# A change to a kernel

A Trainium2 kernel in raw Bass. Each change is traced through the code before it is run; then its result is given, and at the end why.

## The inputs

From the reference program:

~~~python
kernel_name = 'mk_conv_preact_d1_conv_nchw128_r4_928f8c'
_drawn_inputs = setup_inputs
def setup_inputs(seed: int=0):
    np.random.seed(seed)
    _w = jnp.asarray
    def _rec_inputs():
        import jax
        import jax.numpy as jnp
        _gk = jax.random.key(seed)
        x = -7.109e-05 + 0.9999 * jax.random.normal(jax.random.fold_in(_gk, 1), (8, 32, 64, 64), jnp.float32)
        return x
    x = _rec_inputs()
    def _L0_conv_setup():
        import jax, jax.numpy as jnp
        import numpy as np
        B, C, H, W = (8, 32, 64, 64)
        KERNELS = [1, 3, 5]
        def _dwconv(x, w, k):
            return jax.lax.conv_general_dilated(x, w, window_strides=(1, 1), padding=[(k // 2, k // 2), (k // 2, k // 2)], dimension_numbers=('NCHW', 'OIHW', 'NCHW'), feature_group_count=x.shape[1])
        key = jax.random.key(seed)
        ks = jax.random.split(key, 5)
        x = jax.random.normal(ks[0], (B, C, H, W), jnp.float32)
        w1 = jax.random.normal(ks[1], (4 * C, 1, 1, 1), jnp.float32) * 0.2
        w3 = jax.random.normal(ks[2], (4 * C, 1, 3, 3), jnp.float32) * 0.1
        w5 = jax.random.normal(ks[3], (4 * C, 1, 5, 5), jnp.float32) * 0.05
        w_proj = jax.random.normal(ks[4], (4 * C, 12 * C, 1, 1), jnp.float32) * 0.02
        return {'x': x, 'w1': w1, 'w3': w3, 'w5': w5, 'w_proj': w_proj}
    _L0_conv_all = _L0_conv_setup()
    _L0_conv_in = {k: v for k, v in _L0_conv_all.items() if k in ('w1', 'w3', 'w5', 'w_proj')}
    del _L0_conv_all
    return {'x': x, 'L0_conv_w1': _L0_conv_in['w1'], 'L0_conv_w3': _L0_conv_in['w3'], 'L0_conv_w5': _L0_conv_in['w5'], 'L0_conv_w_proj': _L0_conv_in['w_proj']}
def setup_inputs(seed=0):
    import zlib
    import numpy as np
    out = dict(_drawn_inputs(seed))
    spreads = {}
    factors = {}
    for name, (base, spread) in spreads.items():
        noise = np.random.default_rng([zlib.crc32(name.encode()), seed]).standard_normal(out[name].shape)
        drawn = base * np.exp(spread * noise) if base else spread * noise
        out[name] = jnp.asarray(drawn.astype(out[name].dtype))
    for name, factor in factors.items():
        out[name] = (out[name] * factor).astype(out[name].dtype)
    return out
~~~

## The kernel

This version passes the check below.

~~~python
from contextlib import ExitStack
import concourse.bass as bass
from concourse import mybir
ALU = mybir.AluOpType
ACT = mybir.ActivationFunctionType
F32 = mybir.dt.float32
F32R = mybir.dt.float32r
B, C, H, W = 8, 32, 64, 64
PH, PW = H // 2, W // 2
P = 4 * C
HALF = P // 2
PAIRS = B // 2
EPS = 1e-5
BANK_ROWS = 512 // PW
BANKS = PH // BANK_ROWS
PITCH = PW + 2
G_ROWS = PH + 4
G_SIZE = G_ROWS * PITCH + 4
S_SIZE = PH * PITCH + 4
INNER = [(0, 0)] + [(dy, dx) for dy in (-1, 0, 1) for dx in (-1, 0, 1) if (dy, dx) != (0, 0)]
RING = [(dy, dx) for dy in range(-2, 3) for dx in range(-2, 3) if max(abs(dy), abs(dx)) == 2]
EXTRA = [(1, 2), (-1, 2), (1, -2)]
EXTRA_OF = {0: EXTRA}
POOL_TAPS = [(0, 2), (-2, -2), (-2, 2), (2, -2), (2, 2), (-2, -1), (2, 1)]
POOL_N = [5, 5, 5, 6, 6, 6, 6, 6]
POOL_OF = [POOL_TAPS[:n] for n in POOL_N]
DVE_FIRST = (0, -2)
DVE_OF = [[DVE_FIRST] + [t for t in RING if t not in POOL_OF[b] + EXTRA_OF.get(b, []) + [DVE_FIRST]]
          for b in range(B)]
PE_TAPS = INNER + EXTRA
N_INNER, N_PE = len(INNER), len(PE_TAPS)
N_PROD = [len(taps) - 1 for taps in POOL_OF]
PROD_SIZE = max((PH - abs(dy)) * (PW - abs(dx)) for taps in POOL_OF for dy, dx in taps[1:])
LATE = (0, 1)
ADD_X_AT = [(4, 2), (6, 2), (7, 4)]
N_PADS = 7
PRODS = 10
TOP = BANK_ROWS + 1
WARM = (2, 2)
SUMS = 3
SLOTS = 4
def products_before(b):
    return sum(N_PROD[:b])
def steps_before(b):
    return sum(len(DVE_OF[n]) - 1 for n in range(b))
def w5_col(tap):
    return (tap[0] + 2) * 5 + tap[1] + 2
W3_AT, W1_AT = 25, 34
N_COEF = 35
def w3_col(tap):
    return W3_AT + (tap[0] + 1) * 3 + tap[1] + 1
def span(d, lo, hi):
    return max(lo, -d), min(hi, PH - d)
def build(nc, x, w1, w3, w5, wp, out):
    with ExitStack() as ctx:
        def sb(name, shape, dt):
            return ctx.enter_context(nc.sbuf_tensor(name, shape, dt))
        def ps(name, shape):
            return ctx.enter_context(nc.psum_tensor(name, shape, F32))
        def sem(name):
            return ctx.enter_context(nc.semaphore(name))
        X = sb("X", [P, PAIRS, PH, W], F32)
        Y = sb("Y", [P, 2, PH, PW, 2], F32)
        G = sb("G", [P, SLOTS, G_SIZE], F32)
        HI = sb("HI", [P, SLOTS, S_SIZE], F32R)
        LO = sb("LO", [P, SLOTS, S_SIZE], F32R)
        RING_SUM = sb("RING_SUM", [P, SUMS, PH, PW], F32)
        PROD = sb("PROD", [P, PRODS, PROD_SIZE], F32)
        F = sb("F", [P, 2, PH * PW], F32)
        wp_sb = sb("wp_sb", [P, 3 * P], F32)
        w_sb = sb("w_sb", [P, N_COEF], F32)
        coef = sb("coef", [P, N_COEF], F32)
        wpT = sb("wpT", [P, 3, P], F32)
        weff = sb("weff", [P, N_PE, P], F32)
        whi = sb("whi", [P, N_PE, P], F32R)
        wlo = sb("wlo", [P, N_PE, P], F32R)
        ident = sb("ident", [P, P], F32)
        ident_ph = sb("ident_ph", [P, P], F32)
        wp_ph = sb("wp_ph", [P, 3, P], F32)
        avg = sb("avg", [P, P], F32)
        mhalf = sb("mhalf", [P, PAIRS], F32)
        st = sb("st", [P, PAIRS, 4, 6], F32)
        agg = sb("agg", [P, PAIRS, 2], F32)
        dev = sb("dev", [P, PAIRS], F32)
        dev2 = sb("dev2", [P, PAIRS], F32)
        vare = sb("vare", [P, PAIRS], F32)
        rstd = sb("rstd", [P, PAIRS], F32)
        nbias = sb("nbias", [P, PAIRS], F32)
        YP = ps("YP", [P, 2, PH * PW])
        ACC = ps("ACC", [P, PH, PW])
        WT_PS = ps("WT_PS", [P, 512])
        SMALL = ps("SMALL", [P, 512])
        COEF_PS = SMALL[:, 0:N_COEF]
        COMB = [bank[:, 40:40 + 2 * PAIRS].rearrange("p (t s) -> p t s", s=2) for bank in (SMALL, SMALL, WT_PS, WT_PS)]
        x_loaded = [sem(f"x_loaded{t}") for t in range(PAIRS)]
        x_top = sem("x_top")
        wp_loaded, w_loaded = sem("wp_loaded"), sem("w_loaded")
        const_step, pads_zero = sem("const_step"), sem("pads_zero")
        permuted, g_top, hi_top = sem("permuted"), sem("g_top"), sem("hi_top")
        wt_ready, coef_ready = sem("wt_ready"), sem("coef_ready")
        wpT_ready, coef_copied = sem("wpT_ready"), sem("coef_copied")
        w5_scaled, weff_step = sem("w5_scaled"), sem("weff_step")
        whi_ready, wlo_ready, extra_ready = sem("whi_ready"), sem("wlo_ready"), sem("extra_ready")
        extra_low_ready = sem("extra_low_ready")
        bn_done, agg_done, comb_done = sem("bn_done"), sem("agg_done"), sem("comb_done")
        stat_step, rstd_done, stats_ready = sem("stat_step"), sem("rstd_done"), sem("stats_ready")
        stat_step_in = sem("stat_step_in")
        g_ready, hi_ready = sem("g_ready"), sem("hi_ready")
        neg_ready = sem("neg_ready")
        lo_ready = [sem(f"lo_ready{b}") for b in range(B)]
        first_prod, prod_ready, prod_added = sem("first_prod"), sem("prod_ready"), sem("prod_added")
        acc_step, late_done, f_ready = sem("acc_step"), sem("late_done"), sem("f_ready")
        last_bank = sem("last_bank")
        inner_done, conv_done, y_copied = sem("inner_done"), sem("conv_done"), sem("y_copied")
        half_added, last_added, stored = sem("half_added"), sem("last_added"), sem("stored")
        row_added = [sem(f"row_added{t}") for t in range(PAIRS - 1)]
        def image(tile, b, at, rows):
            size = rows * PITCH
            return tile[:, b % SLOTS, at:at + size].rearrange("p (r c) -> p r c", c=PITCH)
        def g_image(b, r0=0, r1=PH):
            return image(G, b, (2 + r0) * PITCH, r1 - r0)[:, :, 2:PITCH]
        def g_tap(b, tap, full=False):
            dy, dx = tap
            v = image(G, b, (2 + dy) * PITCH + 2 + dx, PH)[:, :, 0:PW]
            (r0, r1), (c0, c1) = ((0, PH), (0, PW)) if full else (span(dy, 0, PH), span(dx, 0, PW))
            return v[:, r0:r1, c0:c1]
        def part(tile, tap):
            (r0, r1), (c0, c1) = span(tap[0], 0, PH), span(tap[1], 0, PW)
            return tile[:, r0:r1, c0:c1]
        def prod(b, k):
            (r0, r1), (c0, c1) = span(POOL_OF[b][k + 1][0], 0, PH), span(POOL_OF[b][k + 1][1], 0, PW)
            return PROD[:, (products_before(b) + k) % PRODS, 0:(r1 - r0) * (c1 - c0)].rearrange("p (r c) -> p r c", c=c1 - c0)
        def s_image(tile, b, r0=0, r1=PH):
            return image(tile, b, r0 * PITCH, r1 - r0)[:, :, 2:PITCH]
        def of5(tap):
            return coef[:, w5_col(tap):w5_col(tap) + 1]
        block = ctx.enter_context(nc.Block())
        def load_x(eng, t, s, r0, r1):
            for par in range(2):
                for i in range(2):
                    p0 = HALF * par + C * i
                    src = x[2 * t + par].rearrange("c (h i) w -> i c h w", i=2)[i]
                    eng.dma_start(X[p0:p0 + C, t, r0:r1, :], src[:, r0:r1, :]).then_inc(s, 16)
        @block.sync
        def _(sp):
            load_x(sp, 0, x_top, 0, PH // 2)
            load_x(sp, 0, x_loaded[0], PH // 2, PH)
            for t in range(1, PAIRS):
                load_x(sp, t, x_loaded[t], 0, PH)
            def store(b, r0, r1):
                t, par = b // 2, b % 2
                for i in range(2):
                    p0 = HALF * par + C * i
                    dst = out[b].rearrange("c (h i) w -> i c h w", i=2)[i]
                    sp.dma_start(dst[:, r0:r1, :], X[p0:p0 + C, t, r0:r1, :]).then_inc(stored, 16)
            for t in range(PAIRS - 1):
                sp.wait_ge(row_added[t], 16)
                store(2 * t, 0, PH)
                store(2 * t + 1, 0, PH)
            for half in range(2):
                sp.wait_ge(half_added, half + 1)
                store(B - 2, half * BANK_ROWS, (half + 1) * BANK_ROWS)
            for half in range(2):
                sp.wait_ge(last_added, 2 * half + 2)
                store(B - 1, half * BANK_ROWS, (half + 1) * BANK_ROWS)
            sp.wait_ge(stored, 16 * (2 * B + 4))
        @block.gpsimd
        def _(pool):
            pool.memset(ident[:, :], 0.0).then_inc(const_step, 1)
            pool.memset(avg[:, :], 0.0).then_inc(const_step, 1)
            pool.wait_ge(const_step, 2)
            pool.affine_select(out=ident[:, :], in_=ident[:, :], compare_op=ALU.not_equal, fill=1.0,
                               base=0, pattern=[[-1, P]], channel_multiplier=1).then_inc(const_step, 1)
            pool.affine_select(out=avg[:, :], in_=avg[:, :], compare_op=ALU.not_equal, fill=0.5,
                               base=0, pattern=[[-1, P]], channel_multiplier=1).then_inc(const_step, 1)
            a = avg[:, :].rearrange("p (b i c) -> p b i c", b=2, i=2)
            for i in range(2):
                pool.wait_ge(const_step, 4 + i)
                pool.affine_select(out=a[:, :, i, :], in_=a[:, :, i, :], compare_op=ALU.not_equal, fill=0.5,
                                   base=-C * (1 - i), pattern=[[-HALF, 2], [-1, C]],
                                   channel_multiplier=1).then_inc(const_step, 1)
            pool.memset(mhalf[:, :], -0.5).then_inc(const_step, 1)
            for tile in (HI, LO):
                v = tile[:, :, 0:PH * PITCH].rearrange("p b (r c) -> p b r c", c=PITCH)
                pool.memset(v[:, :, :, 0:2].bitcast(F32), 0.0).then_inc(pads_zero, 1)
                pool.memset(tile[:, :, PH * PITCH:S_SIZE].bitcast(F32), 0.0).then_inc(pads_zero, 1)
            v = G[:, :, 0:G_ROWS * PITCH].rearrange("p b (r c) -> p b r c", c=PITCH)
            pool.memset(v[:, :, 2:PH + 2, 0:2], 0.0).then_inc(pads_zero, 1)
            pool.memset(G[:, :, 0:2 * PITCH], 0.0).then_inc(pads_zero, 1)
            pool.memset(G[:, :, (PH + 2) * PITCH:G_SIZE], 0.0).then_inc(pads_zero, 1)
            def inv_std(n, a, b):
                pool.wait_ge(const_step, 7)
                pool.wait_ge(stat_step, n)
                pool.tensor_tensor(rstd[:, a:b], vare[:, a:b], mhalf[:, a:b], ALU.pow).then_inc(rstd_done, 1)
            def sum_ring(b):
                pool.wait_ge(hi_ready, b + 1)
                if b == 0:
                    pool.tensor_tensor(s_image(LO, b), g_image(b), s_image(HI, b).bitcast(F32),
                                       ALU.subtract).then_inc(lo_ready[0], 1)
                else:
                    pool.wait_ge(pads_zero, N_PADS)
                    pool.wait_ge(neg_ready, b)
                    at, size = 2 * PITCH + 2, PH * PITCH - 2
                    pool.dma_start(LO[:, b % SLOTS, 2:2 + size], G[:, b % SLOTS, at:at + size],
                                   accum_op=ALU.add).then_inc(lo_ready[b], 16)
                pool.wait_ge(first_prod, b + 1)
                for k in range(N_PROD[b]):
                    pool.wait_ge(prod_ready, products_before(b) + k + 1)
                    if k > 0:
                        pool.wait_ge(prod_added, products_before(b) + k)
                    dst = part(RING_SUM[:, b % SUMS, :, :], POOL_OF[b][k + 1])
                    pool.tensor_tensor(dst, dst, prod(b, k), ALU.add).then_inc(prod_added, 1)
                    if (b, k) in ADD_X_AT:
                        add_x(ADD_X_AT.index((b, k)))
            def add_x(t):
                pool.wait_ge(y_copied, 4 * (t + 1))
                pool.dma_start(X[:, t, :, :].rearrange("p h w -> p (h w)"),
                               Y[:, t % 2, :, :, :].rearrange("p h w j -> p (h w j)"),
                               accum_op=ALU.add).then_inc(row_added[t], 16)
            inv_std(1, 0, 1)
            pool.wait_ge(extra_ready, 1)
            pool.tensor_tensor(wlo[:, N_INNER:N_PE, :], weff[:, N_INNER:N_PE, :],
                               whi[:, N_INNER:N_PE, :].bitcast(F32), ALU.subtract).then_inc(extra_low_ready, 1)
            pool.wait_ge(whi_ready, 1)
            pool.tensor_tensor(wlo[:, 0:N_INNER, :], weff[:, 0:N_INNER, :],
                               whi[:, 0:N_INNER, :].bitcast(F32), ALU.subtract).then_inc(wlo_ready, 1)
            sum_ring(0)
            inv_std(2, 1, 2)
            for b in range(1, B):
                sum_ring(b)
                if b == 1:
                    inv_std(3, 2, PAIRS)
            pool.wait_ge(y_copied, 2 * (B - 1))
            for half in range(2):
                rows = slice(half * BANK_ROWS, (half + 1) * BANK_ROWS)
                xr = X[0:HALF, PAIRS - 1, rows, :].rearrange("p h w -> p (h w)")
                yr = Y[0:HALF, (PAIRS - 1) % 2, rows, :, :].rearrange("p h w j -> p (h w j)")
                pool.tensor_tensor(xr, xr, yr, ALU.add).then_inc(half_added, 1)
        @block.scalar
        def _(act):
            act.dma_start(wp_sb[:, :], wp.rearrange("o c a b -> o (c a b)")).then_inc(wp_loaded, 16)
            act.dma_start(w_sb[:, 0:W3_AT], w5.rearrange("c a h w -> c (a h w)")).then_inc(w_loaded, 16)
            act.dma_start(w_sb[:, W3_AT:W1_AT], w3.rearrange("c a h w -> c (a h w)")).then_inc(w_loaded, 16)
            act.dma_start(w_sb[:, W1_AT:N_COEF], w1.rearrange("c a h w -> c (a h w)")).then_inc(w_loaded, 16)
            act.wait_ge(wt_ready, 1)
            for k in range(3):
                act.activation(wpT[:, k, :].rearrange("p (j i o) -> p j i o", j=2, i=2),
                               WT_PS[:, k * P:(k + 1) * P].rearrange("p (i j o) -> p j i o", j=2, i=2),
                               ACT.Copy).then_inc(wpT_ready, 1)
            act.wait_ge(wpT_ready, 3)
            act.wait_ge(coef_copied, 1)
            def scale_w5(n0, n1):
                for n in range(n0, n1):
                    act.activation(weff[:, n, :], wpT[:, 2, :], ACT.Copy,
                                   scale=of5(PE_TAPS[n])).then_inc(w5_scaled, 1)
            scale_w5(0, N_PE)
            act.wait_ge(w5_scaled, N_PE)
            act.activation(whi[:, N_INNER:N_PE, :], weff[:, N_INNER:N_PE, :], ACT.Copy).then_inc(extra_ready, 1)
            def normalise(b, r0, r1, done):
                if b >= SLOTS:
                    act.wait_ge(f_ready, b - SLOTS + 1)
                    act.wait_ge(lo_ready[b - SLOTS], 16 if b > SLOTS else 1)
                t, p0 = b // 2, HALF * (b % 2)
                rows = X[p0:p0 + HALF, t, r0:r1, :].rearrange("p h (w j) -> p h w j", j=2)
                for j in range(2):
                    act.activation(g_image(b, r0, r1)[HALF * j:HALF * (j + 1)], rows[:, :, :, j], ACT.Identity,
                                   bias=nbias[p0:p0 + HALF, t:t + 1],
                                   scale=rstd[p0:p0 + HALF, t:t + 1]).then_inc(done, 1)
            def split(b):
                act.wait_ge(g_ready, 2 * b + 2)
                if b >= SLOTS:
                    act.wait_ge(inner_done, b - SLOTS + 1)
                act.activation(s_image(HI, b), g_image(b), ACT.Copy).then_inc(hi_ready, 1)
                act.wait_ge(hi_ready, b + 1)
                act.activation(s_image(LO, b), s_image(HI, b).bitcast(F32), ACT.Copy,
                               scale=-1.0).then_inc(neg_ready, 1)
            def products(b):
                if b - SUMS in LATE:
                    act.wait_ge(f_ready, b - SUMS + 1)
                elif b > SUMS:
                    act.wait_ge(acc_step, steps_before(b - SUMS) + 1)
                act.activation(RING_SUM[:, b % SUMS, :, :], g_tap(b, POOL_OF[b][0], True), ACT.Copy,
                               scale=of5(POOL_OF[b][0])).then_inc(first_prod, 1)
                for k in range(N_PROD[b]):
                    if products_before(b) + k >= PRODS:
                        act.wait_ge(prod_added, products_before(b) + k - PRODS + 1)
                    act.activation(prod(b, k), g_tap(b, POOL_OF[b][k + 1]), ACT.Copy,
                                   scale=of5(POOL_OF[b][k + 1])).then_inc(prod_ready, 1)
            def copy_y(b):
                act.wait_ge(conv_done, b + 1)
                if b >= 4:
                    act.wait_ge(row_added[b // 2 - 2], 16)
                p0 = HALF * (b % 2)
                for j in range(2):
                    act.activation(Y[p0:p0 + HALF, b // 2 % 2, :, :, j],
                                   YP[HALF * j:HALF * (j + 1), b % 2, :].rearrange("p (h w) -> p h w", w=PW),
                                   ACT.Copy).then_inc(y_copied, 1)
            act.wait_ge(pads_zero, N_PADS)
            act.wait_ge(stats_ready, 1)
            normalise(0, 0, TOP, g_top)
            act.wait_ge(g_top, 2)
            act.activation(s_image(HI, 0, 0, TOP), g_image(0, 0, TOP), ACT.Copy).then_inc(hi_top, 1)
            normalise(0, TOP, PH, g_ready)
            act.wait_ge(g_ready, 2)
            act.activation(s_image(HI, 0, TOP, PH), g_image(0, TOP, PH), ACT.Copy).then_inc(hi_ready, 1)
            products(0)
            for b in range(1, B):
                if b >= 3:
                    copy_y(b - 3)
                if b in (2, 4):
                    act.wait_ge(stats_ready, b // 2 + 1)
                normalise(b, 0, PH, g_ready)
                split(b)
                products(b)
            copy_y(B - 3)
            copy_y(B - 2)
        @block.vector
        def _(dve):
            def permute(dst, src):
                dve.tensor_copy(dst.rearrange("p (j i c) -> p j i c", j=2, i=2),
                                src.rearrange("p (i j c) -> p j i c", i=2, j=2)).then_inc(permuted, 1)
            dve.wait_ge(const_step, 4)
            permute(ident_ph[:, :], ident[:, :])
            dve.wait_ge(wp_loaded, 16)
            for k in range(3):
                permute(wp_ph[:, k, :], wp_sb[:, k * P:(k + 1) * P])
            dve.wait_ge(coef_ready, 1)
            dve.tensor_copy(coef[:, :], COEF_PS).then_inc(coef_copied, 1)
            def bn(t, q0=0, q1=4):
                for q in range(q0, q1):
                    if t == 0 and q == 0:
                        dve.wait_ge(x_top, 64)
                    elif t == 0 and q == 2 or q == 0:
                        dve.wait_ge(x_loaded[t], 64)
                    rows = X[:, t, q * PH // 4:(q + 1) * PH // 4, :].rearrange("p h w -> p (h w)")
                    dve.bn_stats(st[:, t, q, :], rows).then_inc(bn_done, 1)
            def aggregate(t):
                dve.wait_ge(bn_done, 4 * t + 4)
                dve.bn_aggr(agg[:, t, :], st[:, t, :, :].rearrange("p q s -> p (q s)")).then_inc(agg_done, 1)
            def variance(n, a, b):
                dve.wait_ge(comb_done, n)
                dve.tensor_tensor(dev[:, a:b], agg[:, a:b, 0], COMB[a][:, a:b, 0], ALU.subtract).then_inc(stat_step_in, 1)
                dve.wait_ge(stat_step_in, 2 * n - 1)
                dve.tensor_tensor(dev2[:, a:b], dev[:, a:b], dev[:, a:b], ALU.mult).then_inc(stat_step_in, 1)
                dve.wait_ge(stat_step_in, 2 * n)
                dve.scalar_tensor_tensor(vare[:, a:b], dev2[:, a:b], EPS, COMB[a][:, a:b, 1],
                                         ALU.add, ALU.add).then_inc(stat_step, 1)
            def bias(n, a, b):
                dve.wait_ge(rstd_done, n)
                dve.scalar_tensor_tensor(nbias[:, a:b], COMB[a][:, a:b, 0], -1.0, rstd[:, a:b],
                                         ALU.mult, ALU.mult).then_inc(stats_ready, 1)
            def add_w3(*taps):
                for n in taps:
                    dve.wait_ge(w5_scaled, n + 1)
                    dve.scalar_tensor_tensor(weff[:, n, :], wpT[:, 1, :], coef[:, w3_col(INNER[n]):w3_col(INNER[n]) + 1],
                                             weff[:, n, :], ALU.mult, ALU.add).then_inc(weff_step, 1)
            dve.wait_ge(wpT_ready, 3)
            dve.wait_ge(coef_copied, 1)
            bn(0, 0, 2)
            add_w3(0, 1, 2)
            bn(0, 2, 4)
            aggregate(0)
            add_w3(3, 4)
            variance(1, 0, 1)
            add_w3(5, 6)
            bias(1, 0, 1)
            add_w3(7, 8)
            dve.scalar_tensor_tensor(weff[:, 0, :], wpT[:, 0, :], coef[:, W1_AT:W1_AT + 1],
                                     weff[:, 0, :], ALU.mult, ALU.add).then_inc(weff_step, 1)
            dve.wait_ge(weff_step, N_INNER + 1)
            dve.tensor_copy(whi[:, 0:N_INNER, :], weff[:, 0:N_INNER, :]).then_inc(whi_ready, 1)
            bn(1)
            def add_tap(b, k):
                tap, last = DVE_OF[b][k], len(DVE_OF[b]) - 1
                steps, f_image = steps_before(b), F[:, b % 2, :].rearrange("p (h w) -> p h w", w=PW)
                if k > 0:
                    dve.wait_ge(acc_step, steps + k)
                if k == 0 and b in LATE:
                    if b > 0:
                        dve.wait_ge(f_ready, b)
                    dve.wait_ge(g_ready, 2 * b + 2)
                    dve.tensor_scalar(ACC[:, :, :], g_tap(b, tap, True), of5(tap), None,
                                      ALU.mult).then_inc(acc_step, 1)
                elif k == 0:
                    dve.wait_ge(f_ready, b)
                    dve.wait_ge(prod_added, products_before(b + 1))
                    dve.scalar_tensor_tensor(ACC[:, :, :], g_tap(b, tap, True), of5(tap), RING_SUM[:, b % SUMS, :, :],
                                             ALU.mult, ALU.add).then_inc(acc_step, 1)
                elif k < last:
                    dve.scalar_tensor_tensor(part(ACC, tap), g_tap(b, tap), of5(tap), part(ACC, tap),
                                             ALU.mult, ALU.add).then_inc(acc_step, 1)
                elif b in LATE:
                    dve.scalar_tensor_tensor(part(ACC, tap), g_tap(b, tap), of5(tap), part(ACC, tap),
                                             ALU.mult, ALU.add).then_inc(late_done, 1)
                    dve.wait_ge(late_done, LATE.index(b) + 1)
                    if b >= 2:
                        dve.wait_ge(conv_done, b - 1)
                    dve.wait_ge(prod_added, products_before(b + 1))
                    dve.tensor_tensor(f_image, ACC[:, :, :], RING_SUM[:, b % SUMS, :, :], ALU.add).then_inc(f_ready, 1)
                else:
                    if b >= 2:
                        dve.wait_ge(conv_done, b - 1)
                    dve.scalar_tensor_tensor(f_image, g_tap(b, tap, True), of5(tap), ACC[:, :, :],
                                             ALU.mult, ALU.add).then_inc(f_ready, 1)
            between = {(0, 0): lambda: aggregate(1), (0, 2): lambda: (bn(2), aggregate(2)), (0, 3): lambda: variance(2, 1, 2),
                       (0, 4): lambda: bn(3), (0, 6): lambda: aggregate(3), (0, 5): lambda: bias(2, 1, 2),
                       (0, 7): lambda: variance(3, 2, PAIRS), (1, 5): lambda: bias(3, 2, PAIRS)}
            for b in range(B):
                for k in range(len(DVE_OF[b])):
                    add_tap(b, k)
                    if (b, k) in between:
                        between[b, k]()
            for half in range(2):
                dve.wait_ge(last_bank, half + 1)
                r0 = half * BANK_ROWS
                for j in range(2):
                    xr = X[HALF:P, PAIRS - 1, r0:r0 + BANK_ROWS, :].rearrange("p h (w j) -> p h w j", j=2)[:, :, :, j]
                    yr = YP[HALF * j:HALF * (j + 1), 1, r0 * PW:(r0 + BANK_ROWS) * PW].rearrange("p (h w) -> p h w", w=PW)
                    dve.tensor_tensor(xr, yr, xr, ALU.add).then_inc(last_added, 1)
        @block.tensor
        def _(pe):
            pe.wait_ge(const_step, 4)
            for k in range(3):
                pe.wait_ge(permuted, k + 2)
                mm = nc.tensor.transpose(WT_PS[:, k * P:(k + 1) * P], wp_ph[:, k, :], ident[:, :])
            mm.then_inc(wt_ready, 1)
            pe.wait_ge(w_loaded, 48)
            nc.tensor.matmul(COEF_PS, ident_ph[:, :], w_sb[:, :],
                             start=True, stop=True).then_inc(coef_ready, 1)
            def combine(n, a, b):
                pe.wait_ge(const_step, 6)
                pe.wait_ge(agg_done, b)
                nc.tensor.matmul(COMB[a][:, a:b, :].rearrange("p t s -> p (t s)"), avg[:, :],
                                 agg[:, a:b, :].rearrange("p t s -> p (t s)"),
                                 start=True, stop=True).then_inc(comb_done, 1)
            def tap_matmuls(b, n, w, tile, start=False, banks=range(BANKS)):
                dy, dx = PE_TAPS[n]
                c0, c1 = (0, PW) if abs(dx) < 2 else span(dx, 0, PW)
                for bank in banks:
                    r0, r1 = span(dy, bank * BANK_ROWS, (bank + 1) * BANK_ROWS)
                    src = image(tile, b, (r0 + dy) * PITCH + 2 + dx, r1 - r0)[:, :, c0:c1]
                    dst = YP[:, b % 2, r0 * PW:r1 * PW].rearrange("p (r c) -> p r c", c=PW)[:, :, c0:c1]
                    mm = nc.tensor.matmul(dst, w[:, n, :], src, start=start, stop=False, skip_group_check=True)
                return mm
            def high(b):
                if b == 0:
                    for bank, rows_ready in enumerate([hi_top, hi_ready]):
                        pe.wait_ge(rows_ready, 1)
                        for n in range(N_INNER):
                            tap_matmuls(b, n, whi, HI, start=(n == 0), banks=[bank])
                    combine(2, 1, 2)
                    pe.wait_ge(wlo_ready, 1)
                else:
                    pe.wait_ge(hi_ready, b + 1)
                    if b >= 2:
                        pe.wait_ge(y_copied, 2 * (b - 1))
                    for n in range(N_INNER):
                        tap_matmuls(b, n, whi, HI, start=(n == 0))
                if b == 1:
                    combine(3, 2, PAIRS)
                for n in range(N_INNER):
                    tap_matmuls(b, n, wlo, HI)
            def low(b):
                pe.wait_ge(lo_ready[b], 16 if b > 0 else 1)
                for n in range(N_INNER):
                    mm = tap_matmuls(b, n, whi, LO)
                extra = EXTRA_OF.get(b, [])
                if extra:
                    pe.wait_ge(extra_low_ready, 1)
                for tap in extra:
                    n = PE_TAPS.index(tap)
                    tap_matmuls(b, n, whi, HI)
                    tap_matmuls(b, n, wlo, HI)
                    mm = tap_matmuls(b, n, whi, LO)
                mm.then_inc(inner_done, 1)
            def ring(b):
                pe.wait_ge(f_ready, b + 1)
                for bank in range(BANKS):
                    cols = slice(bank * 512, (bank + 1) * 512)
                    mm = nc.tensor.matmul(YP[:, b % 2, cols], wpT[:, 2, :], F[:, b % 2, cols],
                                          start=False, stop=True, skip_group_check=True)
                    if b == B - 1:
                        mm.then_inc(last_bank, 1)
                if b < B - 1:
                    mm.then_inc(conv_done, 1)
            def keep_warm():
                nc.tensor.matmul(YP[:, 0, 0:3 * P], ident[:, :], wp_ph[:, :, :].rearrange("p k o -> p (k o)"),
                                 start=True, stop=True)
            for _ in range(WARM[0]):
                keep_warm()
            combine(1, 0, 1)
            for _ in range(WARM[1]):
                keep_warm()
            pe.wait_ge(whi_ready, 1)
            for b in range(B):
                high(b)
                if b > 0:
                    ring(b - 1)
                low(b)
            ring(B - 1)
_INS = ["x", "L0_conv_w1", "L0_conv_w3", "L0_conv_w5", "L0_conv_w_proj"]
def kernel(**inputs):
    import numpy as _np
    import concourse.bacc as _bacc
    from concourse import mybir as _mybir
    from concourse.bass_utils import run_bass_kernel_spmd as _run
    nc = _bacc.Bacc("TRN2", target_bir_lowering=False, num_devices=1)
    arrays, args = {}, []
    for name in _INS:
        a = _np.ascontiguousarray(inputs[name])
        arrays[f"in_{name}_dram"] = a
        args.append(nc.dram_tensor(f"in_{name}_dram", a.shape, _mybir.dt.from_np(a.dtype), kind="ExternalInput").ap())
    args.append(nc.dram_tensor("out_dram", (B, C, H, W), F32, kind="ExternalOutput").ap())
    build(nc, *args)
    r = _run(nc, [arrays], core_ids=[0])
    return r.results[0]["out_dram"]
~~~

## The check

Each version is built for the chip and then run in the instruction-level simulator with its race detector on. The run must end, and the outputs must be finite and agree with the reference within bounds. A version can fail by a data race, a semaphore race, a deadlock, NaN or inf, wrong values, a read of memory that it has not written, or a refusal by the build. The simulator fills memory that was never written with NaN and refuses most reads of bytes that still belong to an earlier tile. The race detector takes semaphore waits and drains, with what follows from them, as order. Queue order serves between TensorE's matmuls and transposes, except in the row-tile case below; on another engine it does not order a compute instruction's write after an earlier compute instruction's read, whatever the distance. It also counts as data races, when nothing orders them, two engines on one PSUM bank and 32-partition quadrant, reads included; two matmuls from different row tiles of one tiling mode into one bank and quadrant; and two Pool instructions in which different Q7 cores both read or both write the same 16 partitions, the cores being counted from each operand's start partition. A wait on an engine's compute instruction covers its earlier compute instructions. Most reads of SBUF or PSUM bytes last written under another tensor's name are refused, padding included.

## Change 1, to the kernel above

~~~diff
--- before.py
+++ after.py
@@ -39,6 +39,9 @@
 WARM = (2, 2)
 SUMS = 3
 SLOTS = 4
+SPLIT_F = (3, 4, 5, 6)
+HIGH_F_AT = {(5, 1): 3, (6, 0): 4, (7, 0): 5}
+LOW_F_AT = {(4, 3): 3, (5, 3): 4, (6, 3): 5}
 def products_before(b):
     return sum(N_PROD[:b])
 def steps_before(b):
@@ -67,6 +70,10 @@
         RING_SUM = sb("RING_SUM", [P, SUMS, PH, PW], F32)
         PROD = sb("PROD", [P, PRODS, PROD_SIZE], F32)
         F = sb("F", [P, 2, PH * PW], F32)
+        FH = sb("FH", [P, PH * PW], F32R)
+        FL = sb("FL", [P, PH * PW], F32R)
+        w5hi = sb("w5hi", [P, P], F32R)
+        w5lo = sb("w5lo", [P, P], F32R)
         wp_sb = sb("wp_sb", [P, 3 * P], F32)
         w_sb = sb("w_sb", [P, N_COEF], F32)
         coef = sb("coef", [P, N_COEF], F32)
@@ -111,6 +118,8 @@
         first_prod, prod_ready, prod_added = sem("first_prod"), sem("prod_ready"), sem("prod_added")
         acc_step, late_done, f_ready = sem("acc_step"), sem("late_done"), sem("f_ready")
         last_bank = sem("last_bank")
+        f_high, f_low = sem("f_high"), sem("f_low")
+        w5hi_ready, w5lo_ready = sem("w5hi_ready"), sem("w5lo_ready")
         inner_done, conv_done, y_copied = sem("inner_done"), sem("conv_done"), sem("y_copied")
         half_added, last_added, stored = sem("half_added"), sem("last_added"), sem("stored")
         row_added = [sem(f"row_added{t}") for t in range(PAIRS - 1)]
@@ -226,10 +235,17 @@
                                whi[:, 0:N_INNER, :].bitcast(F32), ALU.subtract).then_inc(wlo_ready, 1)
             sum_ring(0)
             inv_std(2, 1, 2)
+            def low_f(b):
+                pool.wait_ge(f_high, SPLIT_F.index(b) + 1)
+                pool.tensor_tensor(FL[:, :], F[:, b % 2, :], FH[:, :].bitcast(F32), ALU.subtract).then_inc(f_low, 1)
             for b in range(1, B):
                 sum_ring(b)
                 if b == 1:
                     inv_std(3, 2, PAIRS)
+                    pool.wait_ge(w5hi_ready, 1)
+                    pool.tensor_tensor(w5lo[:, :], wpT[:, 2, :], w5hi[:, :].bitcast(F32),
+                                       ALU.subtract).then_inc(w5lo_ready, 1)
+            low_f(B - 2)
             pool.wait_ge(y_copied, 2 * (B - 1))
             for half in range(2):
                 rows = slice(half * BANK_ROWS, (half + 1) * BANK_ROWS)
@@ -286,6 +302,8 @@
                         act.wait_ge(prod_added, products_before(b) + k - PRODS + 1)
                     act.activation(prod(b, k), g_tap(b, POOL_OF[b][k + 1]), ACT.Copy,
                                    scale=of5(POOL_OF[b][k + 1])).then_inc(prod_ready, 1)
+                    if (b, k) in HIGH_F_AT:
+                        high_f(HIGH_F_AT[b, k])
             def copy_y(b):
                 act.wait_ge(conv_done, b + 1)
                 if b >= 4:
@@ -295,6 +313,9 @@
                     act.activation(Y[p0:p0 + HALF, b // 2 % 2, :, :, j],
                                    YP[HALF * j:HALF * (j + 1), b % 2, :].rearrange("p (h w) -> p h w", w=PW),
                                    ACT.Copy).then_inc(y_copied, 1)
+            def high_f(b):
+                act.wait_ge(f_ready, b + 1)
+                act.activation(FH[:, :], F[:, b % 2, :], ACT.Copy).then_inc(f_high, 1)
             act.wait_ge(pads_zero, N_PADS)
             act.wait_ge(stats_ready, 1)
             normalise(0, 0, TOP, g_top)
@@ -312,7 +333,10 @@
                 normalise(b, 0, PH, g_ready)
                 split(b)
                 products(b)
+                if b == 1:
+                    act.activation(w5hi[:, :], wpT[:, 2, :], ACT.Copy).then_inc(w5hi_ready, 1)
             copy_y(B - 3)
+            high_f(B - 2)
             copy_y(B - 2)
         @block.vector
         def _(dve):
@@ -405,9 +429,14 @@
             between = {(0, 0): lambda: aggregate(1), (0, 2): lambda: (bn(2), aggregate(2)), (0, 3): lambda: variance(2, 1, 2),
                        (0, 4): lambda: bn(3), (0, 6): lambda: aggregate(3), (0, 5): lambda: bias(2, 1, 2),
                        (0, 7): lambda: variance(3, 2, PAIRS), (1, 5): lambda: bias(3, 2, PAIRS)}
+            def low_f(b):
+                dve.wait_ge(f_high, SPLIT_F.index(b) + 1)
+                dve.tensor_tensor(FL[:, :], F[:, b % 2, :], FH[:, :].bitcast(F32), ALU.subtract).then_inc(f_low, 1)
             for b in range(B):
                 for k in range(len(DVE_OF[b])):
                     add_tap(b, k)
+                    if (b, k) in LOW_F_AT:
+                        low_f(LOW_F_AT[b, k])
                     if (b, k) in between:
                         between[b, k]()
             for half in range(2):
@@ -474,6 +503,18 @@
                     mm = tap_matmuls(b, n, whi, LO)
                 mm.then_inc(inner_done, 1)
             def ring(b):
+                if b in SPLIT_F:
+                    pe.wait_ge(w5lo_ready, 1)
+                    pe.wait_ge(f_high, SPLIT_F.index(b) + 1)
+                    for w, f in ((w5hi, FH), (w5lo, FH), (w5hi, FL)):
+                        if f is FL:
+                            pe.wait_ge(f_low, SPLIT_F.index(b) + 1)
+                        for bank in range(BANKS):
+                            cols = slice(bank * 512, (bank + 1) * 512)
+                            mm = nc.tensor.matmul(YP[:, b % 2, cols], w[:, :], f[:, cols],
+                                                  start=False, stop=f is FL, skip_group_check=True)
+                    mm.then_inc(conv_done, 1)
+                    return
                 pe.wait_ge(f_ready, b + 1)
                 for bank in range(BANKS):
                     cols = slice(bank * 512, (bank + 1) * 512)
~~~

### Trace

1. The diff, hunk by hunk.
 - Constants: `SPLIT_F`, `HIGH_F_AT`, `LOW_F_AT`, keyed by (image, step).
 - SBUF: `FH`, `FL` (1024 F32R each) and `w5hi`, `w5lo` (128 F32R each).
 - Semaphores: `f_high`, `f_low`, `w5hi_ready`, `w5lo_ready`.
 - Pool: `low_f`, the `w5lo` subtract after `inv_std(3, 2, PAIRS)`, and `low_f(B - 2)` after the last `sum_ring`.
 - ACT: `high_f` inside `products`, the `w5hi` copy after `products(1)`, and `high_f(B - 2)` between the last two `copy_y`.
 - DVE: `low_f` after `add_tap`.
 - PE: `ring(b)` for b = 3..6 becomes six F32R matmuls.

2. Space, in bytes per partition. X 32768, Y 16384, G 19648, HI and LO 34944, RING_SUM 12288. PROD is 10 × 930 × 4 = 37200, since tap (-2,-1) gives 30 × 31. F 8192, FH and FL 8192, w5hi and w5lo 1024. wp_sb, wpT and wp_ph 4608; weff, whi and wlo 18432 (N_PE = 12); three 512-byte squares 1536; w_sb and coef 280; the small statistics 512. The total is 196008, and about 196160 if tiles are rounded to 32 bytes. The Trainium skill's SBUF page gives about 208 KiB usable, 212992, so it fits. PSUM is untouched.

3. Operands. The ACT copies F32 into F32R, as for `whi`. The Pool and DVE subtracts have two SBUF inputs, both starting at partition 0, so no quadrant differs. The matmuls take F32R on both sides, N = 512, one bank each: `cols` 0:512 and 512:1024 of `YP[:, b % 2]`. Pool touches no PSUM. `high_f` is defined after `products`, but the first call to `products` comes later, so the name resolves.

4. First writes of the weights. ACT writes `w5hi` from `wpT[:, 2, :]` after its own earlier `act.wait_ge(wpT_ready, 3)`. Pool waits `w5hi_ready` 1, which also covers the earlier ACT writes of `wpT`. PE waits `w5lo_ready` 1, and through it `w5hi`. Can the Pool wait stall? ACT reaches the copy after `products(1)`: indices 4..7 stay below PRODS = 10, so no `prod_added` wait occurs. `inv_std(3)` needs stat_step 3 from `variance` at (0, 7), whose comb_done 3 comes from PE in `high(1)`; none of these needs `w5lo`.

5. FH is a single buffer; can ACT overwrite it while still in use?
 - `high_f(3)` at (5,1) is the first write.
 - `high_f(4)` at (6,0) follows `copy_y(3)`, which opens trip b = 6 and waits conv_done 4. That increment is on the last matmul of `ring(3)`, which had waited f_high 1 and f_low 1. So both the PE reads and the DVE read of FH are finished.
 - `high_f(5)` at (7,0) follows `copy_y(4)`, conv_done 5.
 - `high_f(6)` follows `copy_y(5)`, conv_done 6.
 Every rewrite is covered.

6. FL. DVE writes it for 3, 4 and 5, Pool for 6. The write for 4 waits f_high 2, and ACT issued that after conv_done 4, so the FL reads of `ring(3)` are over. Pool's write waits f_high 4, behind conv_done 6, behind f_low 3: both the write after DVE's write and the write after PE's reads are ordered.

7. F. `ring` no longer waits f_ready for 3..6, but f_high follows f_ready on ACT. The next writer of slot 1 after image 3 is DVE's last step of image 5, which waits conv_done 4. That implies f_high 1 and f_low 1, so ACT's read and DVE's own earlier read are both ordered. Image 6 waits conv_done 5 and image 7 conv_done 6, which cover images 4 and 5. Slot 0 is not written after image 6, so Pool's read has no later writer. DVE's read of F in `low_f` comes after f_high, hence after f_ready.

8. Could f_low, with two incrementing engines, let a wait be met by the wrong one? Pool's increment comes after f_high 4, which needs conv_done 6 and so f_low 3. The values 1, 2, 3 are DVE's alone, and 4 is reached only afterwards. f_high belongs to ACT alone. conv_done still gains one per ring for 0..6: `mm` is the last FL matmul of bank 1, and the skill states that matmuls complete in program order.

9. Deadlock, image 3. DVE stops after (4,3) for f_high 1. ACT must reach (5,1):
 - `copy_y(2)` needs conv_done 3, `ring(2)`, which is unsplit; f_ready 3 is long past. `high(3)` needs y_copied 4 from `copy_y(1)`.
 - `normalise(5)` needs f_ready 2 and lo_ready[1]; `split(5)` needs inner_done 2.
 - `products(5)` needs acc_step steps_before(2)+1, then prod_added 13 and 14 (products_before(5) = 22). Both belong to image 3.
 - f_ready 4 precedes DVE's image 4.
 So f_high 1 arrives.

10. Image 4. DVE stops after (5,3). ACT at (6,0) needs conv_done 4, which PE gives after `high(4)` (y_copied 6) and f_low 1, then prod_added 27-10+1 = 18 and f_ready 5, already issued before image 5. DVE's (5,0) needs prod_added 27, from `products(5)`, complete on ACT by then. Image 5: DVE stops after (6,3). ACT at (7,0) needs conv_done 5, row_added[0] from Pool's (4,2), inner_done 4, prod_added 32-10+1 = 23 and f_ready 6. All lie behind. DVE's images 4, 5 and 6 have 10 taps each, so k = 3 exists.

11. The tail. Pool finishes `sum_ring(7)` with `add_x(2)` at (7,4), waiting y_copied 12 from `copy_y(5)`, which needs `ring(5)`: f_high 3 and f_low 3 from DVE, not from Pool. Next, `high_f(6)` waits f_ready 7; DVE's image 6 ends with conv_done 5. Pool then does `low_f(6)`, PE passes `ring(6)` after `high(7)` (y_copied 12), and `copy_y(6)` gets conv_done 7 and row_added[1]. Pool's next wait, y_copied 14, follows. No cycle closes.

12. Values. w5hi·FH + w5lo·FH + w5hi·FL omits only the product of two residues, the same split as the inner taps use. `start=False` accumulates onto the inner sums, and each bank gets all three terms. The order relative to `low(b)` is unchanged: `ring(b-1)` follows `low(b-1)` on PE.

13. No fault survives. The riskiest new access is ACT's rewrite of the single FH at (6,0); `act.wait_ge(conv_done, b + 1)` in `copy_y(3)` closes it, since `ring(3)` itself waited f_low. The forecast is a pass, with the builder's treatment of DVE writing F32R as the remaining doubt.

Verdict before the run: it passes the check (chance of passing: 90 in 100).

### Result

The version passed the check. It also gave the right result on a Trainium2 chip.

## Why change 1 passed

A near version failed with a data race:

~~~text
RaceCondition: Single-core race (core 0)
WRITE(FH) without proper synchronization with prior op READ(FH) which is PE instruction #410, but this WRITE is only synchronized with PE instructions through #353.
Prior Instruction I-1228 :  PE Matmult out=[dt.float32@YP_set+1024:[[2048, 128], [1, 512]]] in=[dt.float32r@FH_set:[[1024, 128], [1, 512]], dt.float32r@w5lo_set:[[128, 128], [1, 128]]] start_tensor_calc=False stop_tensor_calc=False tile_size=(128, 128) tile_position=(0, 0) 
[cut]
~~~

From that version to this one:

~~~diff
--- before.py
+++ after.py
@@ -336,6 +336,6 @@
                 if b == 1:
                     act.activation(w5hi[:, :], wpT[:, 2, :], ACT.Copy).then_inc(w5hi_ready, 1)
+            copy_y(B - 3)
             high_f(B - 2)
-            copy_y(B - 3)
             copy_y(B - 2)
         @block.vector
~~~

`FH` is one buffer for images 3 to 6, rewritten by ACT for each image and read by PE's `ring`. The rewrite that the near version leaves unordered is the tail `high_f(B - 2)`, image 6. Its own wait, `act.wait_ge(f_ready, b + 1)`, is for f_ready 7. DVE's last step of image 6 had waited only conv_done 5, so that chain covers `ring(4)` but not `ring(5)`.

The missing order comes from `copy_y(B - 3)` on the line before. It runs `act.wait_ge(conv_done, b + 1)` with b = 5, so conv_done 6. The last matmul of `ring(5)` raises that count. PE matmuls complete in program order (TensorE skill page), so all of PE's reads of `FH` for image 5 are over.

The near version only swaps these two lines. Its message names WRITE(FH) against READ(FH) by a PE Matmult with `w5lo_set`, output `YP_set+1024`. `YP` holds 2 × 1024 elements per partition, so this is slot 1, bank 0. Likely it is the `w5lo`·`FH` matmul of `ring(5)`. The write was ordered only through PE instruction #353, the read being #410.

The deciding rule is the check's: queue order on ACT does not order against PE; a semaphore wait must. The version also gave the right result on the chip.

The trace in hindsight. The forecast was right. Step 5 decided it: "`high_f(6)` follows `copy_y(5)`, conv_done 6" is exactly the order that the near version loses. Step 13 named the rewrite at (6,0) as riskiest; it has the same protection through `copy_y(3)`, while the near run broke the tail rewrite. 

The result settles step 13's doubt about DVE writing F32R: the build accepted it. The passing kernel already had `dve.tensor_copy(whi[:, 0:N_INNER, :], ...)`, which writes F32R from DVE. The pass also agrees with the deadlock walk of steps 9 to 11. No step rested on a left-out line.

To carry over. When a change adds a single buffer that one engine refills while TensorE reads it, check for each refill, the tail one too, that an earlier wait on the writer covers the last matmul of the previous round; a wait for the new data's producer may reach only one round further back.
